# A change to a kernel

A Trainium2 kernel in Tile for eight cores. Each change is traced through the code before it is run; then its result is given, and at the end why.

## The inputs

From the reference program:

~~~python
kernel_name = 'mk_seq_preln_d1_jaxref_r8_300691'
~~~

The reference program's inputs, by name, type and shape, before any split over the cores:

~~~text
L0_attn_x: bfloat16 [16, 256, 128]
L0_attn_W_qkv: bfloat16 [128, 384]
L0_attn_ln_gamma: bfloat16 [8]
L0_attn_ln_beta: bfloat16 [8]
L0_attn_W_proj: bfloat16 [128, 128]
L0_attn_b_proj: bfloat16 [128]
L0_ffn_Wqkv: bfloat16 [6, 128, 3072]
L0_ffn_q_scale: bfloat16 [6, 64]
L0_ffn_k_scale: bfloat16 [6, 64]
L0_ffn_Wo: bfloat16 [6, 1024, 128]
L0_ffn_ln_g: bfloat16 [6, 128]
L0_ffn_ln_b: bfloat16 [6, 128]
L0_ffn_W1: bfloat16 [6, 128, 682]
L0_ffn_b1: bfloat16 [6, 682]
L0_ffn_W2: bfloat16 [6, 341, 128]
L0_ffn_b2: bfloat16 [6, 128]
~~~

## The kernel

This version passes the check below. Parts that the changes do not touch are left out, as marked.

~~~python
import re
from contextlib import nullcontext
import numpy as np
import concourse.tile as tile
from concourse import mybir
BF = mybir.dt.bfloat16
F32 = mybir.dt.float32
A = mybir.AluOpType
F = mybir.ActivationFunctionType
# ... lines 10 to 21 stand in the diff
DI = 341
CH = ((0, 128), (128, 128), (256, 85))
def input_shard_spec():
    return {"L0_attn_x": (("core_a", "core_b", "hbm"), None, None)}
def _tables():
    half = np.arange(0, 64, 2, dtype=np.float64)
    inv_freq = 1.0 / 10000.0 ** (half / 64)
    t = np.arange(T, dtype=np.float64)
    ang = inv_freq[:, None] * t[None, :]
    base = (half + 0.4 * 64) / (1.4 * 64)
    power = (t - T // 2) / 16
    sc = base[:, None] ** power[None, :]
    c = np.cos(ang)
    tn = np.sin(ang) / c
    perm = np.arange(T).reshape(2, 4, 32).transpose(0, 2, 1).reshape(-1)
# ... lines 37 to 42 stand in the diff
    bd8 = (p[:, None] // 8 == p[None, :] // 8) / 8.0
    j = np.arange(32)
    oneh = (j[None, :] % 4 == p[:, None] // 32) * 1.0
    a = np.arange(32)
    own = np.where(a[None, :] >= p[:, None] % 32, 0.0, -1e30)
    nxt = np.where(a[None, :] <= p[:, None] % 32, 0.0, -1e30)
# ... lines 49 to 55 stand in the diff
        o += v.shape[1]
    return np.concatenate([np.asarray(v, np.float32) for v in parts.values()], 1), off
def _npbf(x):
    import ml_dtypes
    return x.astype(ml_dtypes.bfloat16)
LN_FUNCS = (F.Ln, F.Exp)
ENGS = ("DVE", "ACT", "PE", "POOL", "SP")
BW = {"SP": 0.05, "ACT": 0.05, "POOL": 0.5}
# ... lines 64 to 90 left out
    return arr.reshape([int(np.prod([sizes[x] for x in grp])) for grp in rhs])
class View:
    def __init__(self, tile_, arr, ops):
        self.tile, self.arr, self.ops = tile_, arr, ops
    @property
    def shape(self):
# ... lines 97 to 99 left out
    def rearrange(self, p, **k):
        return View(self.tile, _rearrange(self.arr, p, **k), self.ops + [lambda v: v.rearrange(p, **k)])
    def unsqueeze(self, i):
        return View(self.tile, np.expand_dims(self.arr, i), self.ops + [lambda v: v.unsqueeze(i)])
    def broadcast_to(self, sh):
        return View(self.tile, np.broadcast_to(self.arr, sh), self.ops + [lambda v: v.broadcast_to(sh)])
    def bitcast(self, dt):
        return View(self.tile, self.arr[:, ::2], self.ops + [lambda v: v.bitcast(dt)])
    def real(self):
        v = self.tile.get()
        for f in self.ops:
            v = f(v)
        return v
class Lazy:
    def __init__(self, make, shape, dtype, name):
        self.make, self.shape, self.dtype, self.name, self.t = make, list(shape), dtype, name, None
# ... lines 116 to 126 left out
class Rec:
    def __init__(self, nc):
        self.nc = nc
        self.ops, self.acc = [], {}
        self.psum, self.rot, self.tag_of = {}, {}, {}
        self.mark, self.bias, self.warm = None, 0, None
        for name, eng in (("vector", "DVE"), ("scalar", "ACT"), ("tensor", "PE"), ("gpsimd", "POOL"), ("sync", "SP")):
            setattr(self, name, Eng(self, eng, getattr(nc, name)))
    def tile(self, t, tag, bufs, psum):
        name = t.name
        if psum:
            self.psum[name] = tag
        else:
            self.rot.setdefault((tag, bufs), []).append(name)
# ... lines 141 to 145 left out
    def add(self, eng, obj, m, a, k):
# ... lines 147 to 150 left out
        op.idx, op.eng, op.mark, op.strm = len(self.ops), eng, self.mark, self.bias
        self.mark = None
        real = lambda x: x.real() if isinstance(x, View) else x
        op.fn = lambda: getattr(obj, m)(*[real(x) for x in a], **{n: real(x) for n, x in k.items()})
        op.preds, op.succs, op.tiles = {}, [], set()
# ... lines 156 to 168 left out
            op.dma = n / 180e3 if "kbd" in out.tile.name else n / 330e3
# ... lines 170 to 198 left out
        for x in aps:
# ... lines 200 to 202 left out
            lst = self.acc.setdefault(name, [])
# ... lines 204 to 214 left out
    def edge(self, a, b, raw=True):
# ... lines 216 to 224 left out
    def schedule(self):
        ops = self.ops
        for (tag, bufs), names in self.rot.items():
# ... lines 228 to 259 left out
    def run(self):
        ops = self.ops
# ... lines 262 to 264 left out
        slots = {tag: [0.0] * n for tag, n in PSUM.items()}
# ... lines 266 to 276 left out
        table, gleft, dmafree, lastmode = False, 0, 1.0, None
# ... lines 278 to 286 left out
        for _ in range(len(ops)):
            bt, be, brs = INF, None, None
            for e in ENGS:
                te, rs = INF, []
                for o in avail[e]:
                    r = o.ready
# ... lines 293 to 299 stand in the diff
                    r = max(r, free[e])
                    if o.tab == "G" and not table:
                        r += 1.28
                    rs.append(r)
                    te = min(te, r)
                if te < bt:
                    bt, be, brs = te, e, rs
            assert be is not None, "no runnable op"
# ... lines 308 to 314 left out
            if o.tab == "G" and not table:
                out.append((st - 1.28, len(out), "G"))
                table, gleft = True, 3
# ... lines 318 to 349 left out
            o.start, o.end = st, st + d
            out.append((st, len(out), o))
            oe = o.end
            if o.tab == "G":
                gleft -= 1
# ... lines 355 to 361 stand in the diff
            done = o.end
            if o.dma is not None:
                dmafree = max(o.end + 1.3, dmafree) + o.dma
                done = dmafree + 0.9
            if o.alloc is not None:
                sl = slots[self.psum[o.alloc]]
# ... lines 368 to 381 left out
    def emit(self, tc):
        order, est = self.schedule()
        self.est = est
        with tc.manual_schedule():
            self.nc.scalar.preload_act_table_set(LNEXP)
            for o in order:
                if o == "G":
                    self.nc.scalar.preload_act_table_set(GELU)
                elif isinstance(o, int):
                    w, ps = self.warm[0].real(), self.warm[1].real()
# ... lines 392 to 394 left out
                else:
                    o.fn()
class Eng:
    def __init__(self, rec, eng, obj):
        self._r, self._e, self._o = rec, eng, obj
    def __getattr__(self, m):
        return lambda *a, **k: self._r.add(self._e, self._o, m, a, k)
class K:
# ... lines 403 to 409 stand in the diff
        self.nc.tile(t, tag, PSUM[tag], True)
        return t
# ... lines 412 to 419 stand in the diff
        bufs = 2 if tag in self.TWO else 1
        sh, nm = [128] + list(shape), f"{name}_{b}_{self.n}"
        t = Lazy(lambda: self.wp.tile(sh, dt, name=nm, tag=f"{tag}_{b}", bufs=bufs), sh, dt, nm)
        self.nc.tile(t, f"{tag}_{b}", bufs, False)
        return t
    def lt(self, shape, dt, name, tag, bufs=2):
        t = Lazy(lambda: self.lp.tile(list(shape), dt, name=name, tag=tag, bufs=bufs), shape, dt, name)
        self.nc.tile(t, "lp" + tag, bufs, False)
        return t
    def tile(self, shape, dt, name):
        return Lazy(lambda: self.cp.tile(list(shape), dt, name=name), shape, dt, name)
    def hp(self, n=0):
        return nullcontext()
    def setup(self):
        nc, ins = self.nc, self.ins
# ... lines 435 to 439 left out
        self.xin = self.tile([128, 4, 128], BF, name="xin")
        vec0 = self.tile([32, 128], BF, name="vec0")
        vec = self.tile([96, 128], BF, name="vec")
# ... lines 443 to 445 left out
        ct = self.tile([128, tab.shape[1]], BF, name="ct")
# ... lines 447 to 466 left out
        for qk, key in enumerate(("L0_ffn_q_scale", "L0_ffn_k_scale")):
# ... lines 468 to 470 left out
        qsb = self.tile([128, 2, 6, 64], BF, name="qsb")
        for qk, key in enumerate(("L0_ffn_q_scale", "L0_ffn_k_scale")):
# ... lines 473 to 478 left out
        self.vec, self.nv, self.qraw, self.vec0 = vec, r, qsb, vec0
        cen = self.tile([128, 128], BF, name="cen")
        ones = self.tile([128, 128], BF, name="ones")
        nc.vector.memset(ones[:], 1.0 / 128)
        nc.vector.tensor_scalar(cen[:], self.c["ident"], 1.0 / 128, None, A.subtract)
        self.c["cen"], self.c["ones"], self.c["seld"] = cen[:], ones[:], self.c["oneh"]
        W0c = self.tile([128, 2, 16, 8], BF, name="W0c")
        self.W0c = W0c
        src = self.W0[:, 0:256].rearrange("p (h d) -> p h d", d=8)
        s0 = self.tile([128, 32], F32, name="s0")
        nc.vector.tensor_reduce(s0[:], src, axis=mybir.AxisListType.X, op=A.add)
        nc.vector.tensor_scalar(s0[:], s0[:], 0.125, None, A.mult)
        nc.vector.tensor_tensor(W0c[:].rearrange("p a h d -> p (a h) d"), src,
# ... lines 492 to 497 stand in the diff
        self.kbd, self.Vm, self.On, self.hh, self.acc = [], [], [], [], []
        for b in range(2):
            vm = self.tile([128, 2, 4, 128], BF, name=f"Vm{b}")
            g.memset(vm[:].rearrange("p a b c -> p (a b c)").bitcast(F32), 0.0)
            self.Vm.append(vm)
        for b in range(2):
            kb = self.tile([128, 4, 2, 2, 4, 128], BF, name=f"kbd{b}")
# ... lines 505 to 509 left out
            hh = self.tile([128, 3, 258], BF, name=f"hh{b}")
# ... lines 511 to 513 left out
        self.L = {}
    def setup1(self):
        nc, cp = self.nc, self.cp
        pv = self.ps()
        nc.tensor.matmul(pv[:, 0:32], self.vec0[:], self.c["ident"][0:32, 0:32], start=True, stop=True)
        self.v0 = self.tile([128, 4], F32, name="v0")
        nc.vector.tensor_copy(self.v0[:], pv[:, 0:4])
    def setup2(self):
        nc, cp = self.nc, self.cp
        nv = self.nv
        ct, dt, a0 = self.tabs
        nc.sync.dma_start(out=ct[:, a0:], in_=dt[:, a0:])
        pv = self.ps()
        nc.tensor.matmul(pv[:, 0:nv], self.vec[0:nv, :], self.c["ident"][0:nv, 0:nv], start=True, stop=True)
        self.vT = self.tile([128, nv], F32, name="vT")
        nc.vector.tensor_copy(self.vT[:], pv[:, 0:nv])
        self.vTb = self.tile([128, nv], BF, name="vTb")
        nc.vector.tensor_copy(self.vTb[:], pv[:, 0:nv])
        selb = self.tile([128, 4, 4, 32], BF, name="selb")
        selr = self.tile([128, 4, 2, 2, 64], BF, name="selr")
        idv = self.c["ident"].rearrange("p (j c x) -> p c j x", c=2, j=2)
        nc.vector.tensor_copy(selb[:], self.c["ident"].rearrange("p (g x) -> p g x", g=4)[:, :, 0:4].unsqueeze(3)
                              .broadcast_to((128, 4, 4, 32)))
        for j in range(2):
            nc.vector.tensor_copy(selr[:, :, j], idv[:, :, j, 0:4].rearrange("p c r -> p r c").unsqueeze(3)
                                  .broadcast_to((128, 4, 2, 64)))
        self.c["selb"] = selb[:].rearrange("p a b c -> p (a b c)")
        self.c["selr"] = selr[:].rearrange("p a b c d -> p (a b c d)")
    def setup3(self):
        nc, cp = self.nc, self.cp
        q0 = self.vi["qs"]
        qv = self.tile([128, 24], F32, name="qv")
        t1 = self.tile([128, 24], F32, name="t1")
        nc.vector.tensor_tensor(t1[:], self.vT[:, q0 : q0 + 24], self.vT[:, q0 : q0 + 24], A.mult)
        nc.vector.tensor_scalar(t1[:], t1[:], 1e-24, 2e-12, A.is_lt, A.mult)
        nc.vector.tensor_tensor(qv[:], self.vT[:, q0 : q0 + 24], t1[:], A.add)
        nc.vector.scalar_tensor_tensor(qv[:], qv[:], 2.0**-20, qv[:], A.mult, A.mult)
        inv = self.tile([128, 24], F32, name="inv")
        nc.vector.reciprocal(inv[:], qv[:])
# ... lines 553 to 559 stand in the diff
        self.qsb = self.tile([128, 2, 6, 2, 32], BF, name="qsbc")
        nc.vector.tensor_tensor(self.qsb[:].rearrange("p a b c d -> p (a b c d)"), qf, t2[:], A.add)
    def load_layer(self, l):
        nc, ins = self.nc, self.ins
        n = lambda s: f"{s}{l}"
        W = self.lt([128, 2048], BF, n("W"), "W", 1)
        nc.sync.dma_start(out=W[:, 1024:2048], in_=ins["L0_ffn_Wqkv"][l, :, 1024:2048])
        nc.sync.dma_start(out=W[:, 0:1024], in_=ins["L0_ffn_Wqkv"][l, :, 0:1024])
        Wv = self.lt([128, 1024], BF, n("Wv"), "Wv", 2)
        nc.sync.dma_start(out=Wv[:], in_=ins["L0_ffn_Wqkv"][l, :, 2048:3072])
        Wo = self.lt([128, 2, 4, 128], BF, n("Wo"), "Wo", 2)
# ... lines 571 to 580 left out
        self.L[l] = dict(W=W, Wv=Wv, Wo=Wo, W1=W1, W2=W2)
    def prep_layer(self, l):
        nc = self.nc
        n = lambda s: f"{s}{l}"
        L = self.L[l]
        W, W1 = L["W"], L["W1"]
        Ws = self.lt([128, 2, 4, 2, 4, 32], BF, n("Ws"), "Ws")
        for qk in (1, 0):
# ... lines 589 to 602 left out
        vv = self.vT[:, vi : vi + 31 : 6].rearrange("p (a c) -> p a c", a=2)
        nc.vector.tensor_tensor(bv[:, :, 0:2], pbv[:, :, 0:2], vv[:, :, 0:2], A.add)
        nc.vector.tensor_tensor(bv[0:85, :, 2], pbv[0:85, :, 2], vv[0:85, :, 2], A.add)
        L["Ws"], L["b1"] = Ws, b1
    def act(self, out, in_, f, **kw):
# ... lines 608 to 621 stand in the diff
        self.act(rs[:], lg[:], F.Exp, scale=-0.5)
        if g is None:
            out(xc[:, 0:T], rs[:])
        else:
            nc.vector.scalar_tensor_tensor(out, xc[:, 0:T], g, rs[:], A.mult, A.mult)
    def attn0(self, b):
        nc, c = self.nc, self.c
        px = self.ps(dt=BF, shape=(128, 1024))
        for t in range(2):
            nc.tensor.transpose(px[:, 128 * t : 128 * t + 128], self.xin[:, 2 * b + t, :], c["ident"])
        xT = self.w(b, "xT", [T], F32)
        nc.vector.tensor_copy(xT[:], px[:, 0:T])
        xb = self.w(b, "xb", [T])
        nc.vector.tensor_copy(xb[:], px[:, 0:T])
        z = self.w(b, "z", [T])
        self.ln(b, xb[:], lambda xc, rs: nc.vector.tensor_tensor(z[:], xc, rs, A.mult))
        yield
        gam = self.v0[:, 0:1]
# ... lines 640 to 653 stand in the diff
            nc.vector.scalar_tensor_tensor(q[:], pq[:, 0:T], gam, rs[:], A.mult, A.mult)
            qn.append(q)
        q = self.w(b, "q0f", [T])
        nc.vector.tensor_scalar(q[:], qn[0][:], bet, None, A.add)
        km = self.w(b, "k0m", [4, T])
        hmf = self.hmf
        for cc in range(4):
# ... lines 661 to 667 stand in the diff
                    Vm[:, w2, cc].rearrange("p (R k) -> p R k", R=4)[:, :, 8 * cc : 8 * cc + 8],
                    pv[:, 0:128].rearrange("p (R k) -> p R k", R=4)[:, :, 8 * cc : 8 * cc + 8], F.Copy)
# ... lines 670 to 676 stand in the diff
                        for Ri in range(2):
                            R = 2 * Rp + Ri
                            t0 = 128 * w2 + 64 * u
# ... lines 680 to 689 stand in the diff
                    for R in range(4):
                        for u in range(2):
                            col = od * 128 + w2 * 64
                            lh = Vm[64 * u : 64 * u + 64, w2, cc, 32 * R : 32 * R + 32] if od == 0 else \
                                c["onesc"][64 * u : 64 * u + 64, 32 * cc : 32 * cc + 32]
                            nc.tensor.matmul(O[u][32 * R : 32 * R + 32, col : col + 64], lh,
                                             P[64 * u : 64 * u + 64, R, cc, w2, :], start=cc == 0, stop=cc == 3)
        On = self.w(b, "O0n", [2, 2, 64])
# ... lines 698 to 703 stand in the diff
                                    rs[:].rearrange("p (w q) -> p w q", w=2), A.mult)
        y = self.ps()
        nc.tensor.matmul(y[:, 0:T], self.Wp0[:], On[:].rearrange("p a b c -> p (a b c)"), start=True, stop=True)
        x1 = self.w(b, "x1", [T], F32)
        bp = self.v0[:, 2:3]
        nc.vector.scalar_tensor_tensor(x1[:], y[:, 0:T], bp, xT[:], A.add, A.add)
        x1b = self.w(b, "x1b", [T])
        nc.vector.scalar_tensor_tensor(x1b[:], y[:, 0:T], bp, xT[:], A.add, A.add)
        yield
        xf = self.w(b, "xf", [T + 1], F32)
        xs = self.w(b, "xs", [T + 1])
        nc.gpsimd.memset(xf[0:64, T : T + 1], 0.0)
        nc.gpsimd.memset(xf[64:128, 0:1], 0.0)
        def skew(xc, rs):
            nc.vector.tensor_tensor(xf[0:64, 0:T], xc[0:64, :], rs[0:64, :], A.mult)
            nc.vector.tensor_tensor(xf[64:128, 1 : T + 1], xc[64:128, :], rs[64:128, :], A.mult)
            nc.vector.tensor_copy(xs[:], xf[:])
# ... lines 721 to 726 stand in the diff
        xs = self.xs[b]
        x0 = xs[:, 0:T]
        xp = x0.rearrange("p (v w a) -> p v a w", v=2, w=4)
        raw = [self.w(b, "rawq", [4, 2, T]), self.w(b, "rawk", [4, 2, T])]
# ... lines 731 to 748 stand in the diff
                for h in range(2):
                    for g in range(4):
                        nc.tensor.matmul(ss[32 * g : 32 * g + 32, 0:T], self.wsel[:, qk * 12 + 2 * l + h], sq[qk][:, g, h],
                                         start=h == 0, stop=h == 1)
                lg = self.w(b, "lk" if qk else "lq", [T], F32)
                rr = self.w(b, "rk" if qk else "rq", [T])
                self.act(lg[:], ss[:, 0:T], F.Ln, bias=1e-30)
                self.act(rr[:], lg[:], F.Exp, scale=-0.5)
                for g2 in range(2):
                    pr = self.ps()
                    for gi in range(2):
# ... lines 760 to 787 stand in the diff
                    nc.sync.dma_start(
                        out=self.kbd[b][32 * r : 32 * r + 32, gs, :, :, r].rearrange("p g h w t -> p (g h w) t"),
                        in_=kr[32 * r : 32 * r + 32, gs].rearrange("p g h (w t) -> p (g h w) t", w=2))
# ... lines 791 to 803 stand in the diff
                    nc.tensor.matmul(pv[32 * r : 32 * r + 32, wi * 256 : wi * 256 + 256].rearrange("p (g d) -> p g d", g=4),
                                     xs[:, 32 * w : 32 * w + 32], Wv[:, r], start=True, stop=True)
            self.act(V[:, 2 * w2 : 2 * w2 + 2].rearrange("p w g d -> p (w g d)"), pv[:], F.Copy)
        rotp(1, 0)
        yield
        rotp(1, 1)
        rmsp(0)
# ... lines 811 to 821 stand in the diff
                n = 64 if w < 7 else 32
                for h in range(2):
                    nc.tensor.matmul(S[:, 64 * w : 64 * w + n],
# ... lines 825 to 833 stand in the diff
            for g in (2 * j, 2 * j + 1):
                nc.tensor.matmul(dn[32 * g : 32 * g + 32, 0:T], c["seld"], P[:, g, :, 0:32], start=True, stop=False,
                                 skip_group_check=True)
# ... lines 837 to 855 stand in the diff
                        for cc in range(2):
                            g, r = 2 * j + cc, 2 * rp + ri
                            nc.tensor.matmul(O[ri][64 * cc : 64 * cc + 64, 32 * w : 32 * w + n],
                                             V[32 * r : 32 * r + 32, w, g, :], P[32 * r : 32 * r + 32, g, w, 0:n],
                                             start=w == 0, stop=w == 7, skip_group_check=True)
                for ri in range(2):
                    r = 2 * rp + ri
                    nc.vector.tensor_tensor(On[:, r, j, 1 : T + 1], O[ri][:, 0:T], rb[:, r], A.mult)
# ... lines 864 to 868 left out
                    nc.tensor.matmul(y[64 * hf : 64 * hf + 64, 0 : T + 1], L["Wo"][:, j, r, 64 * hf : 64 * hf + 64],
                                     On[:, r, j, 1 - hf : 258 - hf], start=(r == 0 and j == 0), stop=(r == 3 and j == 1))
        xs2 = self.w(b, "xs", [T + 1])
        xa = self.w(b, "xa", [T + 1], F32)
        with self.hp():
            nc.vector.tensor_tensor(xs2[:], y[:, 0 : T + 1], self.xf[b][:], A.add)
        nc.vector.tensor_tensor(xa[:], y[:, 0 : T + 1], self.xf[b][:], A.add)
        xn = self.w(b, "xn", [T])
        with self.hp():
            self.ln(b, xs2[:, 0:T], xn[:], self.vT[:, self.vi["lng"] + l : self.vi["lng"] + l + 1])
        yield
        ge = self.w(b, "ge", [3, T])
        hh = self.hh[b]
# ... lines 882 to 888 stand in the diff
                    nc.tensor.matmul(p[0:k, ag * T : ag * T + T], L["W1"][:, ag * DI + o : ag * DI + o + k], xn[:],
                                     start=True, stop=True)
            for ci, (o, k) in enumerate(CH):
                self.act(ge[0:k, ci], pf[ci][0:k, T : 2 * T], F.Gelu, bias=L["b1"][0:k, 3 + ci : 4 + ci])
                nc.vector.scalar_tensor_tensor(hh[0:k, ci, 1 : T + 1], pf[ci][0:k, 0:T], L["b1"][0:k, ci : ci + 1],
                                               ge[0:k, ci], A.add, A.mult)
            y2 = self.ps()
            for ci, (o, k) in enumerate(CH):
                k2 = 86 if ci == 2 else k
                for hf in range(2):
                    nc.tensor.matmul(y2[64 * hf : 64 * hf + 64, 0 : T + 1], L["W2"][0:k2, ci, 64 * hf : 64 * hf + 64],
                                     hh[0:k2, ci, 1 - hf : 258 - hf], start=ci == 0, stop=ci == 2)
            xsn = self.w(b, "xs", [T + 1])
            nc.vector.tensor_tensor(xsn[:], y2[:, 0 : T + 1], xa[:], A.add)
        xf = self.w(b, "xf", [T + 1], F32)
# ... lines 904 to 909 stand in the diff
        xf, x1 = self.xf[b], self.x1[b]
        nc.vector.tensor_tensor(xo[0:64, :], xf[0:64, 0:T], x1[0:64, :], A.add)
        nc.vector.tensor_tensor(xo[64:128, :], xf[64:128, 1 : T + 1], x1[64:128, :], A.add)
        for t in range(2):
            pt = self.ps(dt=BF, shape=(128, 1024))
            nc.tensor.transpose(pt[:, 0:128], xo[:, t::2], self.c["ident"])
            nc.vector.tensor_copy(self.mine[:, b, t], pt[:, 0:128])
        yield
    def stream(self, b):
# ... lines 919 to 937 stand in the diff
            yield
        yield from at
        for l in range(DEPTH):
            it = self.layer(b, l)
            for i, _ in enumerate(it):
                if b == 0 and l + 1 < DEPTH and i == 9:
                    self.load_layer(l + 1)
                    self.prep_layer(l + 1)
                yield
        yield from self.fin(b)
    def run(self):
        tc, nc = self.tc, self.nc
# ... lines 950 to 963 stand in the diff
                cc.remote_dma_broadcast_einops(every, self.mine[:].real().rearrange("p b t c -> p (b t c)"), remote_sem=recv,
                                               repeat="R p f -> S p R f")
                cc.wait_inc(recv, 16, acquire=[every])
            nc.sync.dma_start(out=self.outs[0][:, :, :].rearrange("(r b) (p t) c -> p r b (t c)", b=2, t=2),
                              in_=every.rearrange("p r (b f) -> p r b f", b=2))
def kernel(tc: tile.TileContext, ins: dict, outs: list) -> None:
    K(tc, ins, outs).run()
~~~

## The check

Each version is built for the chip and then run in the instruction-level simulator with its race detector on. The run must end, and the outputs must be finite and agree with the reference within bounds. A version can fail by a data race, a semaphore race, a deadlock, NaN or inf, wrong values, a read of memory that it has not written, or a refusal by the build. The simulator fills memory that was never written with NaN and refuses most reads of bytes that still belong to an earlier tile. Tile gives a tile its slot at its first write; tiles of one tag take their slots in the order in which the code first writes them, while other ready work may be reordered; a deadlock over slots is found when the kernel is built.

## Change 1, to the kernel above

~~~diff
--- before.py
+++ after.py
@@ -10,12 +10,234 @@
 LNEXP = "natural_log_exp_and_others"
 GELU = "gelu_and_others"
 DEPTH = 6
-BIAS = 8.0
+BIAS = 9.044
 PHASE = 0.0
-POOLQ = (3,)
-STICK = 3.0
-OFF = {}
-PSUM = {"ev": 2, "so": 3, "tr": 2, "wu": 1}
+LIMIT = 41.0
+STICK = 2.516
+OFF = {
+    (0, "ACT:P"): -35.31,
+    (0, "ACT:V"): 43.78,
+    (0, "ACT:Vm"): -173.16,
+    (0, "ACT:ct"): 123.37,
+    (0, "ACT:dlg2"): 122.51,
+    (0, "ACT:ge"): 59.61,
+    (0, "ACT:lk"): 7.09,
+    (0, "ACT:lnlg"): 65.07,
+    (0, "ACT:lnrs"): 49.75,
+    (0, "ACT:lnsq"): 100.83,
+    (0, "ACT:lq"): -120.39,
+    (0, "ACT:o0l0"): 58.68,
+    (0, "ACT:o0l1"): 33.02,
+    (0, "ACT:o0r0"): -46.18,
+    (0, "ACT:o0r1"): 79.16,
+    (0, "ACT:q0l0"): -82.64,
+    (0, "ACT:q0l1"): -30.50,
+    (0, "ACT:q0r0"): -30.10,
+    (0, "ACT:q0r1"): 18.93,
+    (0, "ACT:q0s0"): 86.90,
+    (0, "ACT:q0s1"): 99.35,
+    (0, "ACT:rawk"): -37.43,
+    (0, "ACT:rawq"): -42.36,
+    (0, "ACT:rb0"): -10.54,
+    (0, "ACT:rb1"): 20.74,
+    (0, "ACT:rec0"): -42.71,
+    (0, "ACT:rec1"): 87.88,
+    (0, "ACT:rk"): -63.31,
+    (0, "ACT:rq"): -81.38,
+    (0, "ACT:vec"): -75.81,
+    (0, "DVE:O0n"): 29.47,
+    (0, "DVE:On"): 12.00,
+    (0, "DVE:W0c"): -12.87,
+    (0, "DVE:ab"): 82.69,
+    (0, "DVE:acc"): -51.39,
+    (0, "DVE:am"): -42.02,
+    (0, "DVE:cen"): -23.14,
+    (0, "DVE:flag"): 53.80,
+    (0, "DVE:fm"): 117.87,
+    (0, "DVE:hh"): -116.22,
+    (0, "DVE:hmf"): -23.38,
+    (0, "DVE:k0m"): 19.91,
+    (0, "DVE:kr"): 33.99,
+    (0, "DVE:mine"): 82.37,
+    (0, "DVE:ones"): -94.15,
+    (0, "DVE:q0f"): 48.40,
+    (0, "DVE:q0n0"): 113.93,
+    (0, "DVE:q0n1"): 109.67,
+    (0, "DVE:qr"): 88.76,
+    (0, "DVE:rCk"): 113.63,
+    (0, "DVE:rCq"): -62.72,
+    (0, "DVE:rawk"): 11.73,
+    (0, "DVE:rawq"): -6.97,
+    (0, "DVE:s"): 63.37,
+    (0, "DVE:sqk"): -97.12,
+    (0, "DVE:sqq"): 18.65,
+    (0, "DVE:v"): -50.71,
+    (0, "DVE:vec"): -112.30,
+    (0, "DVE:wu"): -1.56,
+    (0, "DVE:x1"): 4.71,
+    (0, "DVE:x1b"): -67.65,
+    (0, "DVE:xT"): -97.10,
+    (0, "DVE:xa"): -27.79,
+    (0, "DVE:xb"): -100.88,
+    (0, "DVE:xf"): -60.62,
+    (0, "DVE:xn"): 29.13,
+    (0, "DVE:xo"): 5.26,
+    (0, "DVE:xs"): -68.75,
+    (0, "DVE:z"): -35.46,
+    (0, "PE:O0n|Wp"): 55.10,
+    (0, "PE:On|Wo"): -4.25,
+    (0, "PE:P|V"): 0.40,
+    (0, "PE:P|Vm"): -57.42,
+    (0, "PE:P|ct"): 1.72,
+    (0, "PE:W0c|z"): -84.56,
+    (0, "PE:Ws|xs"): 84.21,
+    (0, "PE:Wv|xs"): 29.45,
+    (0, "PE:W|hh"): -73.39,
+    (0, "PE:W|xn"): -30.50,
+    (0, "PE:W|z"): 126.52,
+    (0, "PE:ab|ct"): -49.97,
+    (0, "PE:cen|x1b"): 9.69,
+    (0, "PE:cen|xb"): -125.41,
+    (0, "PE:cen|xs"): 36.39,
+    (0, "PE:ct|ct"): 37.25,
+    (0, "PE:ct|q0s0"): 176.88,
+    (0, "PE:ct|q0s1"): -94.02,
+    (0, "PE:ct|xin"): -99.12,
+    (0, "PE:ct|xo"): -122.51,
+    (0, "PE:k0m|q0f"): 51.79,
+    (0, "PE:kbd|qr"): 2.50,
+    (0, "PE:lnsq|ones"): -110.61,
+    (0, "PE:rec0|selr"): 12.41,
+    (0, "PE:rec1|selr"): 45.05,
+    (0, "PE:rk|selb"): 96.07,
+    (0, "PE:rq|selb"): 156.60,
+    (0, "PE:sqk|wsel"): -13.68,
+    (0, "PE:sqq|wsel"): 12.90,
+    (0, "POOL:On"): -75.73,
+    (0, "POOL:Vm"): -62.23,
+    (0, "POOL:acc"): -6.90,
+    (0, "POOL:hh"): -196.33,
+    (0, "POOL:kbd"): -10.86,
+    (0, "POOL:l2"): -34.93,
+    (0, "POOL:qr"): 56.84,
+    (0, "POOL:qsb"): 30.48,
+    (0, "POOL:sqq"): 82.45,
+    (0, "POOL:vec"): 1.70,
+    (0, "POOL:vp"): -4.32,
+    (0, "POOL:xf"): -26.88,
+    (0, "SP:W"): -34.54,
+    (0, "SP:Wp"): -126.69,
+    (0, "SP:kbd"): 49.17,
+    (0, "SP:xin"): 21.64,
+    (1, "ACT:P"): -12.62,
+    (1, "ACT:V"): -81.48,
+    (1, "ACT:Vm"): -1.55,
+    (1, "ACT:dlg2"): 113.36,
+    (1, "ACT:ge"): -124.62,
+    (1, "ACT:lk"): 4.88,
+    (1, "ACT:lnlg"): 75.69,
+    (1, "ACT:lnrs"): -88.13,
+    (1, "ACT:lnsq"): 6.36,
+    (1, "ACT:lq"): 125.29,
+    (1, "ACT:o0l0"): -30.11,
+    (1, "ACT:o0l1"): 99.49,
+    (1, "ACT:o0r0"): -140.62,
+    (1, "ACT:o0r1"): -14.58,
+    (1, "ACT:q0l0"): 80.04,
+    (1, "ACT:q0l1"): 55.85,
+    (1, "ACT:q0r0"): -44.54,
+    (1, "ACT:q0r1"): 39.81,
+    (1, "ACT:q0s0"): 61.87,
+    (1, "ACT:q0s1"): 48.28,
+    (1, "ACT:rawk"): -36.29,
+    (1, "ACT:rawq"): -46.42,
+    (1, "ACT:rb0"): 37.33,
+    (1, "ACT:rb1"): -10.70,
+    (1, "ACT:rec0"): -51.90,
+    (1, "ACT:rec1"): 85.57,
+    (1, "ACT:rk"): 33.67,
+    (1, "ACT:rq"): 117.30,
+    (1, "DVE:O0n"): -30.03,
+    (1, "DVE:On"): 25.15,
+    (1, "DVE:b1e"): 33.52,
+    (1, "DVE:hh"): 130.97,
+    (1, "DVE:inv"): 62.19,
+    (1, "DVE:k0m"): -73.99,
+    (1, "DVE:kr"): -1.11,
+    (1, "DVE:mine"): 79.35,
+    (1, "DVE:q0f"): 98.55,
+    (1, "DVE:q0n0"): -16.25,
+    (1, "DVE:q0n1"): 44.06,
+    (1, "DVE:qr"): 9.80,
+    (1, "DVE:qsbc"): 148.60,
+    (1, "DVE:qv"): -95.31,
+    (1, "DVE:rCk"): 72.40,
+    (1, "DVE:rCq"): 15.85,
+    (1, "DVE:rawk"): 72.05,
+    (1, "DVE:rawq"): -41.43,
+    (1, "DVE:selb"): -153.76,
+    (1, "DVE:selr"): -62.33,
+    (1, "DVE:sqk"): 30.01,
+    (1, "DVE:sqq"): 38.36,
+    (1, "DVE:t"): -111.61,
+    (1, "DVE:v"): 26.85,
+    (1, "DVE:vT"): -58.10,
+    (1, "DVE:vTb"): -35.53,
+    (1, "DVE:wsel"): 86.64,
+    (1, "DVE:x1"): -32.30,
+    (1, "DVE:x1b"): -63.14,
+    (1, "DVE:xT"): -22.32,
+    (1, "DVE:xa"): -64.49,
+    (1, "DVE:xb"): 71.52,
+    (1, "DVE:xf"): -6.03,
+    (1, "DVE:xn"): -152.67,
+    (1, "DVE:xo"): 5.99,
+    (1, "DVE:xs"): 104.56,
+    (1, "DVE:z"): -17.15,
+    (1, "PE:O0n|Wp"): 106.69,
+    (1, "PE:On|Wo"): -0.10,
+    (1, "PE:P|V"): -2.26,
+    (1, "PE:P|Vm"): -21.39,
+    (1, "PE:P|ct"): 1.56,
+    (1, "PE:W0c|z"): -93.66,
+    (1, "PE:Ws|xs"): -9.26,
+    (1, "PE:Wv|xs"): -127.41,
+    (1, "PE:W|hh"): -5.31,
+    (1, "PE:W|vTb"): -42.93,
+    (1, "PE:W|xn"): 32.81,
+    (1, "PE:W|z"): 2.68,
+    (1, "PE:cen|x1b"): -27.89,
+    (1, "PE:cen|xb"): -6.12,
+    (1, "PE:cen|xs"): 2.45,
+    (1, "PE:ct|ct"): 35.26,
+    (1, "PE:ct|q0s0"): -63.60,
+    (1, "PE:ct|q0s1"): 24.65,
+    (1, "PE:ct|vec"): 10.41,
+    (1, "PE:ct|xin"): -101.57,
+    (1, "PE:ct|xo"): -33.86,
+    (1, "PE:k0m|q0f"): -63.36,
+    (1, "PE:kbd|qr"): 36.35,
+    (1, "PE:lnsq|ones"): 35.03,
+    (1, "PE:rec0|selr"): 7.21,
+    (1, "PE:rec1|selr"): 28.09,
+    (1, "PE:rk|selb"): -105.90,
+    (1, "PE:rq|selb"): 13.34,
+    (1, "PE:sqk|wsel"): -15.35,
+    (1, "PE:sqq|wsel"): -77.02,
+    (1, "POOL:Ws"): -75.09,
+    (1, "POOL:acc"): 51.88,
+    (1, "POOL:l2"): 74.13,
+    (1, "POOL:qr"): 8.03,
+    (1, "POOL:sqq"): 54.60,
+    (1, "POOL:vp"): 108.04,
+    (1, "POOL:xf"): 38.80,
+    (1, "SP:W"): 27.64,
+    (1, "SP:Wo"): -72.41,
+    (1, "SP:Wv"): -87.81,
+    (1, "SP:ct"): -77.60,
+    (1, "SP:kbd"): -124.56,
+}
+PSUM = {"ps": 7, "wu": 1}
 TICK, WARM = 3.4133, 3060
 GAP = 0.2
 T = 256
@@ -37,6 +259,7 @@
     ctab = np.stack([c * sc, (c / sc)[:, perm]], 1) * 1024.0
     ctab = np.tile(ctab, (4, 1, 1)).reshape(128, 2 * T)
     tk = tn[:, perm]
+    stab = np.tile(np.stack([c * sc * tn, -c * sc * tn], 1) * 1024.0, (4, 1, 1)).reshape(128, 2 * T)
     ttab = np.tile(np.stack([tn, -tn, tk, -tk], 1), (4, 1, 1)).reshape(128, 4 * T)
     p = np.arange(128)
     ident = np.eye(128)
@@ -49,7 +272,7 @@
     mask = np.concatenate([own, nxt], 1)
     hm = np.stack([((p // 8) % 4 == cc) * 1.0 for cc in range(4)], 1)
     onesc = np.stack([np.tile(((np.arange(32) // 8) == cc) * 1.0, (128, 1)) for cc in range(4)], 1).reshape(128, 128)
-    parts = dict(ident=ident, hm=hm, bd8=bd8, onesc=onesc, oneh=oneh, mask=mask, ctab=ctab, ttab=ttab)
+    parts = dict(ident=ident, hm=hm, bd8=bd8, onesc=onesc, oneh=oneh, mask=mask, ctab=ctab, ttab=ttab, stab=stab)
     off, o = {}, 0
     for k, v in parts.items():
         off[k] = (o, v.shape[1])
@@ -293,7 +516,7 @@
                     if o.alloc is not None:
                         tag = self.psum[o.alloc]
                         r = max(r, min(slots[tag])) if slots[tag] else INF
-                        if table and o.mark != "pf" and tag == "so":
+                        if table and o.mark != "pf" and len(slots[tag]) < 2:
                             r = INF
                     if table and o.tab == "L":
                         r = INF
@@ -355,7 +578,7 @@
                 if gleft == 0:
                     out.append((o.end, len(out), "L"))
                     table, oe = False, o.end + 1.28
-            elif o.mark == "pregelu" and slots["so"]:
+            elif o.mark == "pregelu" and slots["ps"]:
                 out.append((o.end, len(out), "G"))
                 table, gleft, oe = True, 3, o.end + 1.28
             free[e] = st + 0.026 if e == "PE" else oe
@@ -403,7 +626,7 @@
     def __init__(self, tc, ins, outs):
         self.tc, self.ins, self.outs = tc, ins, outs
         self.nc = Rec(tc.nc)
-    def ps(self, tag="tr", shape=(128, 512), dt=F32):
+    def ps(self, tag="ps", shape=(128, 512), dt=F32):
         self.n = getattr(self, "n", 0) + 1
         nm = f"ps{self.n}"
         t = Lazy(lambda: self.pp.tile(list(shape), dt, name=nm, tag=tag, bufs=PSUM[tag]), shape, dt, nm)
@@ -412,8 +635,8 @@
     SHARE = dict(q0l0="fa", q0l1="fa", q0r0="fb", q0r1="fb", lnlg="fa", lnrs="fb", lk="fa", lq="fa", dlg="fa",
                  o0l0="fa", o0l1="fa", o0r0="fb", o0r1="fb", lnsq="ba", q0s0="ba", q0s1="ba", q0n0="bb", q0n1="bb",
                  xb="bc", z="bd", x1b="bc", q0f="bd2", xn="bc", O0n="bd", xo="bc", xn0="fb",
-                 P="sqk", rb0="sqq", rb1="kr")
-    TWO = ("fa", "fb", "ba", "bb", "bc", "xs", "xf", "v", "dlg2")
+                 k0m="rCk", Sb="rCq", l2="v", nm="v", ms="v", sel0="ge", nm9="ge", P="sqk", rb0="sqq", rb1="kr")
+    TWO = ("fa", "fb", "ba", "bb", "bc", "xs", "xf", "v", "vp")
     def w(self, b, name, shape, dt=BF):
         self.n = getattr(self, "n", 0) + 1
         tag = self.SHARE.get(name, name)
@@ -492,6 +715,11 @@
                                 s0[:].unsqueeze(2).broadcast_to((128, 32, 8)), A.subtract)
         self.hmf = self.tile([128, 4], F32, name="hmf")
         nc.vector.tensor_copy(self.hmf[:], self.c["hm"])
+        self.accs = []
+        for b in range(2):
+            ac = self.tile([128, T], F32, name=f"acc{b}")
+            g.memset(ac[:], 0.0)
+            self.accs.append(ac)
         wu = self.tile([128, 512], BF, "wu")
         nc.vector.memset(wu[:], 0.0)
         self.nc.warm = (wu[:], self.ps("wu")[:])
@@ -553,7 +781,7 @@
         self.wsel = self.tile([128, 24, 32], BF, name="wsel")
         nc.vector.tensor_tensor(self.wsel[:], self.c["oneh"].unsqueeze(1).broadcast_to((128, 24, 32)),
                                 inv[:].unsqueeze(2).broadcast_to((128, 24, 32)), A.mult)
-        t2 = self.tile([128, 768], F32, name="t2")
+        t2 = self.tile([128, 768], BF, name="t2")
         qf = self.qraw[:].rearrange("p a b c -> p (a b c)")
         nc.vector.tensor_tensor(t2[:], qf, qf, A.mult)
         nc.vector.tensor_scalar(t2[:], t2[:], 1e-24, 2e-12, A.is_lt, A.mult)
@@ -608,14 +836,13 @@
         return self.nc.scalar.activation(out, in_, f, **kw)
     def ln(self, b, xb, out, g=None):
         nc = self.nc
-        xc = self.ps("so")
+        xc = self.ps()
         nc.tensor.matmul(xc[:, 0:T], self.c["cen"], xb, start=True, stop=True)
         sq = self.w(b, "lnsq", [T])
         self.act(sq[:], xc[:, 0:T], F.Square)
-        va = self.ps()
-        nc.tensor.matmul(va[:, 0:T], self.c["ones"], sq[:], start=True, stop=True)
+        nc.tensor.matmul(xc[:, T : 2 * T], self.c["ones"], sq[:], start=True, stop=True)
         lg = self.w(b, "lnlg", [T], F32)
-        self.act(lg[:], va[:, 0:T], F.Ln, bias=1e-5)
+        self.act(lg[:], xc[:, T : 2 * T], F.Ln, bias=1e-5)
         rs = self.w(b, "lnrs", [T], F32)
         if g is not None:
             nc.mark = "pregelu"
@@ -640,14 +867,14 @@
         bet = self.v0[:, 1:2]
         qn = []
         for qk in range(2):
-            pq = self.ps("so")
+            pq = self.ps()
             nc.tensor.matmul(pq[:, 0:T], self.W0c[:, qk].rearrange("p h d -> p (h d)"), z[:], start=True, stop=True)
             sq = self.w(b, f"q0s{qk}", [T])
             self.act(sq[:], pq[:, 0:T], F.Square)
-            pv = self.ps()
-            nc.tensor.matmul(pv[:, 0:T], c["bd8"], sq[:], start=True, stop=True)
+            pv = pq[:, T : 2 * T]
+            nc.tensor.matmul(pv, c["bd8"], sq[:], start=True, stop=True)
             lg = self.w(b, f"q0l{qk}", [T], F32)
-            self.act(lg[:], pv[:, 0:T], F.Ln, bias=1e-5)
+            self.act(lg[:], pv, F.Ln, bias=1e-5)
             rs = self.w(b, f"q0r{qk}", [T], F32)
             self.act(rs[:], lg[:], F.Exp, scale=-0.5)
             q = self.w(b, f"q0n{qk}", [T])
@@ -661,7 +888,7 @@
             nc.vector.tensor_scalar(km[:, cc], qn[1][:], bet, hmf[:, cc : cc + 1], A.add, A.mult)
         Vm = self.Vm[b]
         for w2 in range(2):
-            pv = self.ps("ev")
+            pv = self.ps()
             nc.tensor.matmul(pv[:, 0:128], z[:, 128 * w2 : 128 * w2 + 128], self.W0[:, 256:384], start=True, stop=True)
             for cc in range(4):
                 nc.scalar.activation(
@@ -670,7 +897,7 @@
         yield
         P = self.w(b, "P", [4, 4, 2, 64])
         for Rp in range(2):
-            S = [self.ps("so") for _ in range(2)]
+            S = [self.ps() for _ in range(2)]
             for cc in range(4):
                 for w2 in range(2):
                     for u in range(2):
@@ -680,10 +907,13 @@
                             nc.tensor.matmul(S[Ri][64 * u : 64 * u + 64, (cc * 2 + w2) * 64 : (cc * 2 + w2) * 64 + 64],
                                              km[32 * R : 32 * R + 32, cc, t0 : t0 + 64],
                                              q[32 * R : 32 * R + 32, t0 : t0 + 64], start=True, stop=True)
+            if self.safe:
+                for Ri in range(2):
+                    self.sub0(b, S[Ri])
             for Ri in range(2):
                 self.act(P[:, 2 * Rp + Ri].rearrange("p a b c -> p (a b c)"), S[Ri][:], F.Exp)
         yield
-        O = [self.ps("so") for _ in range(2)]
+        O = [self.ps() for _ in range(2)]
         for od in range(2):
             for w2 in range(2):
                 for cc in range(4):
@@ -698,6 +928,11 @@
         for u in range(2):
             lg = self.w(b, f"o0l{u}", [128], F32)
             self.act(lg[:], O[u][:, 128:256], F.Ln)
+            if not self.safe:
+                ac = self.accs[b][:, 128 * u : 128 * u + 128]
+                l2 = self.w(b, "l2", [T], F32)[:, 0:128]
+                nc.gpsimd.tensor_tensor(l2, lg[:], lg[:], A.mult)
+                nc.gpsimd.tensor_tensor(ac, ac, l2, A.add)
             rs = self.w(b, f"o0r{u}", [128], F32)
             self.act(rs[:], lg[:], F.Exp, scale=-1.0)
             nc.vector.tensor_tensor(On[:, :, u], O[u][:, 0:128].rearrange("p (w q) -> p w q", w=2),
@@ -721,6 +956,48 @@
         self.ln(b, x1b[:], skew)
         self.x1[b], self.xf[b], self.xs[b] = x1, xf, xs
         yield
+    def sub0(self, b, S):
+        nc, c = self.nc, self.c
+        Sb = self.w(b, "Sb", [512])
+        self.act(Sb[:], S[:], F.Copy)
+        pt = self.ps(dt=BF, shape=(128, 1024))
+        for cc in range(4):
+            nc.tensor.transpose(pt[:, 128 * cc : 128 * cc + 128], Sb[:, 128 * cc : 128 * cc + 128], c["ident"])
+        M = self.w(b, "Mx", [4, 2])
+        nc.vector.tensor_reduce(M[:].rearrange("p c u -> p (c u)"),
+                                pt[:, 0:512].rearrange("p (x k) -> p x k", k=64), axis=mybir.AxisListType.X, op=A.max)
+        pm = self.ps(dt=BF, shape=(128, 1024))
+        for cc in range(4):
+            nc.tensor.transpose(pm[0:2, 128 * cc : 128 * cc + 128], M[:, cc], c["ident"])
+        nm = self.w(b, "nm", [512])
+        nc.vector.tensor_scalar(nm[0:2, :], pm[0:2, 0:512], -1.0, None, A.mult)
+        sel = self.w(b, "sel0", [2, 64])
+        nc.vector.tensor_copy(sel[0:2], c["ident"][0:2, 0:2].unsqueeze(2).broadcast_to((2, 2, 64)))
+        nc.tensor.matmul(S[:], sel[0:2].rearrange("p a b -> p (a b)"), nm[0:2, :], start=False, stop=True,
+                         skip_group_check=True)
+    def sub(self, b, S):
+        nc, c = self.nc, self.c
+        Sb = self.w(b, "Sb", [512])
+        self.act(Sb[:], S[:], F.Copy)
+        pt = self.ps(dt=BF, shape=(128, 1024))
+        for wp in range(4):
+            nc.tensor.transpose(pt[:, 128 * wp : 128 * wp + 128], Sb[:, 128 * wp : 128 * wp + 128], c["ident"])
+        M = self.w(b, "Mx", [4, 4])
+        nc.vector.tensor_reduce(M[:].rearrange("p c u -> p (c u)"),
+                                pt[:, 0:512].rearrange("p (x k) -> p x k", k=32), axis=mybir.AxisListType.X, op=A.max)
+        pm = self.ps(dt=BF, shape=(128, 1024))
+        for wp in range(4):
+            nc.tensor.transpose(pm[0:4, 128 * wp : 128 * wp + 128], M[:, wp], c["ident"])
+        ms = self.w(b, "ms", [8, 2, 32])
+        nc.vector.tensor_scalar(ms[0:4].rearrange("p w h i -> p (w h i)"), pm[0:4, 0:512], -1.0, None, A.mult)
+        nm = self.w(b, "nm9", [9, 32])
+        nc.vector.memset(nm[0:4, 8], 0.0)
+        nc.vector.tensor_copy(nm[0:4, 0], ms[0:4, 0, 0])
+        nc.vector.tensor_tensor(nm[0:4, 1:8], ms[0:4, 1:8, 0], ms[0:4, 0:7, 1], A.min)
+        sel = c["selb"][0:4, 0:128]
+        Sv = S[:].rearrange("p (w h i) -> p w h i", w=8, h=2)
+        for h in range(2):
+            nc.tensor.matmul(Sv[:, :, h], sel, nm[0:4, h : h + 8], start=False, stop=True, skip_group_check=True)
     def layer(self, b, l):
         nc, c = self.nc, self.c
         L = self.L[l]
@@ -731,18 +1008,27 @@
         sq = [self.w(b, "sqq", [4, 2, T]), self.w(b, "sqk", [4, 2, T])]
         rC = [self.w(b, "rCq", [4, T]), self.w(b, "rCk", [4, T])]
         kr = self.w(b, "kr", [4, 2, T])
+        qr = self.w(b, "qr", [4, 2, T])
         def rawp(qk):
-            for g in range(4):
-                pq = self.ps("ev")
+            for g in range(4) if qk == 1 else (2, 3, 0, 1):
+                pq = self.ps()
                 for h in range(2):
                     o = pq[:, h * T : h * T + T]
                     nc.tensor.matmul(o if qk == 0 else o.rearrange("p (v a w) -> p v a w", v=2, w=4),
                                      L["Ws"][:, qk, g, h].rearrange("p r d -> p (r d)"), x0 if qk == 0 else xp,
                                      start=True, stop=True)
                 self.act(raw[qk][:, g].rearrange("p h t -> p (h t)"), pq[:], F.Copy)
-                eng = nc.vector if qk == 1 else nc.gpsimd
+                eng = nc.vector if qk == 1 or g < 2 else nc.gpsimd
                 r2 = raw[qk][:, g].rearrange("p h t -> p (h t)")
                 eng.tensor_tensor(sq[qk][:, g].rearrange("p h t -> p (h t)"), r2, r2, A.mult)
+        def prep():
+            stb = c["stab"].rearrange("p (h t) -> p h t", h=2)
+            cb = c["ctab"][:, 0:T].unsqueeze(1).broadcast_to((128, 2, T))
+            for g in (2, 3):
+                v = self.w(b, "vp", [2, T])
+                nc.gpsimd.tensor_tensor(v[:, ::-1], raw[0][:, g], stb, A.mult)
+                nc.gpsimd.tensor_tensor(qr[:, g], raw[0][:, g], cb, A.mult)
+                nc.gpsimd.tensor_tensor(qr[:, g], qr[:, g], v[:], A.add)
         def rmsp(qk):
             with self.hp(200 if qk == 1 else 100):
                 ss = self.ps()
@@ -760,28 +1046,23 @@
                         g = 2 * g2 + gi
                         nc.tensor.matmul(pr[:, gi * T : gi * T + T], c["selb"][:, 128 * g : 128 * g + 128], rr[:],
                                          start=True, stop=True)
+                    if qk == 0 and g2 == 1:
+                        for g in (2, 3):
+                            nc.vector.scalar_tensor_tensor(
+                                qr[:, g], pr[:, (g - 2) * T : (g - 1) * T].unsqueeze(1).broadcast_to((128, 2, T)), 1e12 / 1024,
+                                qr[:, g], A.min, A.mult)
+                        continue
                     nc.vector.scalar_tensor_tensor(
                         rC[qk][:, 2 * g2 : 2 * g2 + 2], pr[:].rearrange("p (g t) -> p g t", g=2), 1e12 / 1024,
                         c["ctab"][:, qk * T : qk * T + T].unsqueeze(1).broadcast_to((128, 2, T)), A.min, A.mult)
-        qr = self.w(b, "qr", [4, 2, T])
         def rotp(qk, G):
             gs = slice(2 * G, 2 * G + 2)
             u, rot = raw[qk], (qr, kr)[qk]
             v = self.w(b, "v", [2, 2, T])
             tt = c["ttab"][:, 2 * T * qk : 2 * T * qk + 2 * T].rearrange("p (h t) -> p h t", h=2)
-            lst = POOLQ if qk == 0 and G == 1 else ()
-            for g in lst:
-                nc.gpsimd.tensor_tensor(u[:, g], raw[qk][:, g], rC[qk][:, g].unsqueeze(1).broadcast_to((128, 2, T)), A.mult)
-                nc.gpsimd.tensor_tensor(v[:, g - 2, ::-1], u[:, g], tt, A.mult)
-                nc.gpsimd.tensor_tensor(rot[:, g], u[:, g], v[:, g - 2], A.add)
-            ge = [g for g in range(2 * G, 2 * G + 2) if g not in lst]
-            if ge:
-                n = len(ge)
-                gs = slice(ge[0], ge[0] + n)
-                vs = slice(ge[0] - 2 * G, ge[0] - 2 * G + n)
-                nc.vector.tensor_tensor(u[:, gs], raw[qk][:, gs], rC[qk][:, gs].unsqueeze(2).broadcast_to((128, n, 2, T)), A.mult)
-                nc.vector.tensor_tensor(v[:, vs, ::-1], u[:, gs], tt.unsqueeze(1).broadcast_to((128, n, 2, T)), A.mult)
-                nc.vector.tensor_tensor(rot[:, gs], u[:, gs], v[:, vs], A.add)
+            nc.vector.tensor_tensor(u[:, gs], raw[qk][:, gs], rC[qk][:, gs].unsqueeze(2).broadcast_to((128, 2, 2, T)), A.mult)
+            nc.vector.tensor_tensor(v[:, :, ::-1], u[:, gs], tt.unsqueeze(1).broadcast_to((128, 2, 2, T)), A.mult)
+            nc.vector.tensor_tensor(rot[:, gs], u[:, gs], v[:], A.add)
             if qk == 1:
                 gs = slice(2 * G, 2 * G + 2)
                 for r in range(4):
@@ -791,13 +1072,14 @@
         rawp(1)
         yield
         rawp(0)
+        prep()
         yield
         rmsp(1)
         yield
         V = self.w(b, "V", [8, 4, 64])
         Wv = L["Wv"][:].rearrange("p (g r d) -> p r g d", g=4, r=4)
         for w2 in range(4):
-            pv = self.ps("ev")
+            pv = self.ps()
             for wi in range(2):
                 w = 2 * w2 + wi
                 for r in range(4):
@@ -811,11 +1093,9 @@
         yield
         rotp(0, 0)
         yield
-        rotp(0, 1)
-        yield
         P = self.w(b, "P", [4, 8, 64])
         for g in range(4):
-            S = self.ps("so")
+            S = self.ps()
             nc.mark = "mask"
             nc.tensor.matmul(S[:].rearrange("p (w t) -> p w t", w=8), c["ident"], c["mask"].unsqueeze(1).broadcast_to((128, 8, 64)), start=True, stop=False, skip_group_check=True)
             for w in range(8):
@@ -825,9 +1105,12 @@
                                      self.kbd[b][:, g, h, w // 4].rearrange("p r (a w) -> p (r a) w", w=4)[:, :, w % 4],
                                      qr[:, g, h, 32 * w : 32 * w + n], start=False,
                                      stop=(w == 7 and h == 1), skip_group_check=True)
+            if self.safe:
+                self.sub(b, S)
             self.act(P[:, g].rearrange("p w t -> p (w t)"), S[:], F.Exp, scale=8.0)
         yield
         On = self.On[b]
+        lg = self.w(b, "dlg2", [T], F32)
         for j in range(2):
             dn = self.ps()
             js = slice(64 * j, 64 * j + 64)
@@ -837,19 +1120,22 @@
             for g in (2 * j, 2 * j + 1):
                 nc.tensor.matmul(dn[32 * g : 32 * g + 32, 32:T], c["seld"], P[:, g, 0:7, 32:64], start=False, stop=True,
                                  skip_group_check=True)
-            lg = self.w(b, "dlg2", [T], F32)
             rec = self.w(b, f"rec{j}", [T])
             self.act(lg[js], dn[js, 0:T], F.Ln)
             self.act(rec[js], lg[js], F.Exp, scale=-1.0)
+            if j == 1 and not self.safe:
+                l2 = self.w(b, "l2", [T], F32)
+                nc.gpsimd.tensor_tensor(l2[:], lg[:], lg[:], A.mult)
+                nc.gpsimd.tensor_tensor(self.accs[b][:], self.accs[b][:], l2[:], A.add)
             rb = self.w(b, f"rb{j}", [4, T])
             for rp in range(2):
-                pr = self.ps("ev")
+                pr = self.ps()
                 for ri in range(2):
                     r = 2 * rp + ri
                     nc.tensor.matmul(pr[:, ri * T : ri * T + T], c["selr"][js, 128 * (2 * r + j) : 128 * (2 * r + j) + 128],
                                      rec[js], start=True, stop=True)
                 self.act(rb[:, 2 * rp : 2 * rp + 2], pr[:].rearrange("p (r t) -> p r t", r=2), F.Copy)
-                O = [self.ps("so") for _ in range(2)]
+                O = [self.ps() for _ in range(2)]
                 for w in range(8):
                     n = 64 if w < 7 else 32
                     for ri in range(2):
@@ -882,7 +1168,7 @@
         pf = []
         with self.hp():
             for ci, (o, k) in enumerate(CH):
-                p = self.ps("so")
+                p = self.ps()
                 pf.append(p)
                 for ag in (1, 0):
                     nc.mark = "pf"
@@ -904,6 +1190,18 @@
         nc.vector.tensor_tensor(xf[:], y2[:, 0 : T + 1], xa[:], A.add)
         self.xf[b], self.xs[b] = xf, xsn
         yield
+    def check(self):
+        nc = self.nc
+        nc.vector.tensor_tensor(self.accs[0][:], self.accs[0][:], self.accs[1][:], A.max)
+        am = self.w(1, "am", [1], F32)
+        nc.vector.tensor_reduce(am[:], self.accs[0][:], axis=mybir.AxisListType.X, op=A.max)
+        ab = self.w(1, "ab", [1])
+        nc.vector.tensor_scalar(ab[:], am[:], 1e30, None, A.min)
+        pf = self.ps()
+        nc.tensor.matmul(pf[0:1, 0:128], ab[:], self.c["ident"], start=True, stop=True)
+        fm = self.w(1, "fm", [1], F32)
+        nc.vector.tensor_reduce(fm[0:1], pf[0:1, 0:128], axis=mybir.AxisListType.X, op=A.max)
+        nc.vector.tensor_scalar(self.flag[:], fm[0:1], LIMIT * LIMIT, None, A.is_le)
     def fin(self, b):
         nc = self.nc
         xo = self.w(b, "xo", [T])
@@ -919,19 +1217,21 @@
         at = self.attn0(b)
         with self.hp(400 if b == 0 else 0):
             next(at)
-        if b == 0:
+        if b == 0 and not self.safe:
             self.setup1()
         yield
         with self.hp(400 if b == 0 else 0):
             next(at)
         yield
         if b == 0:
-            self.setup2()
+            if not self.safe:
+                self.setup2()
             self.load_layer(0)
             with self.hp(400):
                 next(at)
             yield
-            self.setup3()
+            if not self.safe:
+                self.setup3()
             with self.hp(400):
                 next(at)
             self.prep_layer(0)
@@ -950,14 +1250,29 @@
         with tc.sbuf_pool(name="cp", bufs=1) as self.cp, tc.sbuf_pool(name="lp", bufs=2) as self.lp, \
                 tc.sbuf_pool(name="wp", bufs=1) as self.wp, tc.psum_pool(name="pp", bufs=6) as self.pp:
             self.mine = self.tile([128, 2, 2, 128], BF, name="mine")
+            self.flag = self.tile([1, 1], mybir.dt.int32, name="flag")
+            self.safe = False
             self.setup()
             self.x1, self.xf, self.xs = [None, None], [None, None], [None, None]
             for b in range(2):
                 nc.bias = 1 - b
                 for _ in self.stream(b):
                     pass
+                if b == 1:
+                    self.check()
             nc.emit(tc)
-            nc = nc.nc
+            ok = tc.nc.values_load(self.flag[:].real(), min_val=0, max_val=1)
+            with tc.If(ok == 0, preferred_fallthrough_block=False):
+                self.safe = True
+                self.nc = Rec(tc.nc)
+                self.L = {}
+                for b in range(2):
+                    for _ in self.stream(b):
+                        pass
+                with tc.manual_schedule():
+                    for o in self.nc.ops:
+                        o.fn()
+            nc = tc.nc
             every = self.kbd[0][:, 0:2].real().rearrange("p g h w r t -> p (g h w r t)").rearrange("p (r f) -> p r f", r=8)
             with tc.collective(replica_groups=[list(range(8))], shared_outs=[every], sems=1) as cc:
                 (recv,) = cc.sems
~~~

### Trace

**Step 1. Hunks in order.**
- Constants: `BIAS`, `LIMIT`, `STICK`, a filled `OFF`, and PSUM tags `ev/so/tr` merged into `ps` with 7 banks, plus `wu` with 1.
- `_tables`: a new `stab`, 512 columns, appended after `ttab`.
- Recorder `run`: gates on `len(slots[tag]) < 2` and `slots["ps"]`.
- `ps` default tag, `SHARE`, `TWO`: `k0m`→`rCk`, `l2`→`v`, `vp` double, `dlg2` single.
- `setup`: `accs`, two [128, 256] F32 tiles. `setup3`: `t2` becomes BF.
- `ln` and `attn0`: the variance goes to columns T:2T of the same bank; `sub0` if safe; `l2` sums if not.
- New `sub0` and `sub`. `layer`: `prep`, `qr` moved earlier, `rotp(0, 1)` and one yield removed, `dlg2` once per layer, `l2` sums.
- `check`, the `safe` guards in `stream`, and in `run` a `values_load`, a `tc.If`, and a second recording replayed in order.

**Step 2. PSUM.** `ps` 7 + `wu` 1 = 8 banks. The BF shape (128, 1024) is 2 KiB, one bank. In `ln`, the `ones` matmul with `start=True` into 256:512 clears the bits of a bank whose columns 0:256 `xc` still holds. The Trainium skill's PSUM page says that `first_mm` clears bits and not data. Nothing later accumulates onto `xc`, so the DVE read gets its values. The same holds for `pq` in `attn0`.

**Step 3. Rotation algebra.** In `prep`, `v[:, ::-1]` gives v[1] = raw0·c·sc·tn·1024 and v[0] = −raw1·c·sc·tn·1024. Then qr = raw·ctab + v. `rmsp(0)` with g2 = 1 multiplies by min(pr, 1e12/1024), taking columns 0:256 for g = 2 and 256:512 for g = 3. The old form was (raw·rC)(1, ±tn) with rC = min(pr)·ctab, so the two agree up to rounding. Are rC[0] groups 2 and 3 read anywhere unwritten? `rotp(0, 0)` reads slice 0:2 only, and `rotp(0, 1)` is gone. One PSUM input and one SBUF input are legal on VectorE, and the GpSimd operands (`raw`, `stab`, `ctab`, `qr`, `v`) are all SBUF.

**Step 4. New names.** Is `g` defined where `g.memset(ac[:], 0.0)` stands? `g.memset(vm...)` follows with only printed lines between, none of which defines it, so it was bound earlier. `c["stab"]` comes from tables filled in omitted lines. The columns lie at the end, and `ct[:, a0:]` loads the tail in `setup2`, before the layers.

**Step 5. The removed yield.** `stream` still tests `i == 9`. Printed yields of the new `layer`: after `rawp(1)` 0, `rawp(0)` 1, `rmsp(1)` 2, `rotp(1, 0)` 3, `rmsp(0)` 4, `rotp(0, 0)` 5, the S loop 6; later one after `xn` and one at the end. That makes nine, indices 0 to 8, unless the omitted lines 864 to 868 hold another. Those five lines must hold `y` and the loops over j, r and hf, four lines for the printed indentation; the fifth may well be a yield. With it the last index is 9 and the load comes at the layer's end. The lines are left out, so this stays unproved.

**Step 6. Accumulators.** `lg` (`dlg2`) is written at partitions 0:64 for j = 0 and 64:128 for j = 1; `l2` reads all 128 only at j = 1. `accs` is zeroed first. In `attn0` the slices 0:128 and 128:256 are both added. `check` takes a maximum, clips at 1e30, transposes through `ident` and writes `flag` as an int32 0 or 1. Every read has a writer.

**Step 7. SBUF growth.** Added: `accs` 2 KiB, `stab` 1 KiB, `vp` 4 KiB. Freed: `k0m` 4 KiB, one `dlg2` buffer per b 2 KiB, `t2` 1.5 KiB. Growth is about nil.

**Step 8. Safe branch, bits.** `sub0` ends with a `start=False` matmul over all of `S`. Before it, every score block was written with `start=True`, each clearing the bits of its bank × quadrants. Only the last block per quadrant (cc = 3, w2 = 1) keeps set bits; the other columns would be overwritten with the negated maximum. That is wrong, but only if the branch runs. The limit is a sum of squares of 41² = 1681 over seven attention steps, so log-denominators near 15 would be needed throughout. Ordinary inputs should give flag 1.

**Step 9. Safe branch, slots.** The branch is built whether or not it runs. Its body is

`for b in range(2): for _ in self.stream(b): pass`

followed, under `tc.manual_schedule()`, by `for o in self.nc.ops: o.fn()`. There is no `schedule()` here, so emission is recording order: all of b = 0, then all of b = 1.

Who loads the weights? `self.load_layer(0)` stands under `if b == 0:`, and later layers load under `if b == 0 and l + 1 < DEPTH and i == 9`. So b = 1 reads the same `self.L[l]` tiles that b = 0 loaded.

`Wv` and `Wo` come from `self.lt(..., 2)` and `Ws` has the default of 2, so two slots serve six layers. By trips for b = 0:
- Before layer 0: Wo0 takes slot 0.
- In layer 0: `load_layer(1)`, Wo1 takes slot 1.
- In layer 1: `load_layer(2)`, Wo2 needs slot 0 and so the end of Wo0.
- In layer 4: `load_layer(5)`, Wo5 needs the end of Wo3.

Wo0's last readers are the y matmuls of `layer(1, 0)`, recorded after all of `layer(0, 5)` and `fin(0)`. `layer(0, 2)`'s matmuls need Wo2, Wo2's DMA needs Wo0's slot, and that slot is free only after b = 1's matmuls, which stand behind `layer(0, 2)` on the same in-order engine. That is a cycle.

**Step 10. Does the main path close this?** There `emit` calls `self.schedule()`, which reads `rot` and the successor edges, so b = 1's layer 0 can be placed before Wo2's load. In the safe branch the new `Rec` records `rot` too, but nothing reads it. The new branch therefore loses the ordering that made two slots enough.

**Step 11. Other places.** `Sb` on `rCq` is written after `rotp(0, 0)` has used it; `nm9` on `ge` precedes `ge`; `ms` on `v` follows the rotations. The 7 PSUM slots are used in sequence. In the main path the gate of two free slots leaves one for `pf`.

**Step 12. Weighing.** The slot cycle of step 9 is met when the kernel is built, on every input, ahead of any run. Step 8's overwriting needs the branch to be taken. Step 5 is possible but rests on unseen lines. The forecast is a deadlock over the `lp` slots found by the build. The doubt is whether `manual_schedule` really keeps the replay order inside the `If`.

Verdict before the run: it deadlocks (chance of passing: 22 in 100).

### Result

The version deadlocked.

~~~text
concourse.bass_interp.DeadlockException: Deadlock detected!
Tile Wv2_8424 (needed by I-8425, InstDMACopy from kernel.py::377) is waiting for a slot of tag 'Wv' of pool 'lp' (bufs=2); all of that tag's slots are held by Wv0_6924, Wv1_7830.
Tile Ws2_8437 (needed by I-8438, InstTensorTensor from kernel.py::377) is waiting for a slot of tag 'Ws' of pool 'lp' (bufs=2); all of that tag's slots are held by Ws0_7233, Ws1_7843.
If the tiles on a line above must be live at the same time, raise bufs= for their tag or give some of them another tag.
Core 0, ins I-8427, InstDMACopy from kernel.py::377 deadlocked waiting for instruction I-8425, InstDMACopy from kernel.py::377 to start in instruction I-8427
Core 0, ins I-8428, InstDMACopy from kernel.py::377 deadlocked waiting for instruction I-8427, InstDMACopy from kernel.py::377 to start in instruction I-8428
Core 0, ins I-8440, InstTensorTensor from kernel.py::377 deadlocked waiting for instruction I-8439, InstTensorTensor f
~~~

## Trying a fix

Step 9 found this fault. Wv0_6924 and Wv1_7830, and likewise Ws0_7233 and Ws1_7843, are held for `stream(1)`, which is replayed after all of `stream(0)`; Wv2_8424 and Ws2_8437 therefore find no slot among `bufs=2`. I-8427 and I-8428 queue behind I-8425.

~~~diff
--- before.py
+++ after.py
@@ -1224,5 +1224,5 @@
             next(at)
         yield
-        if b == 0:
+        if b == 0 or self.safe:
             if not self.safe:
                 self.setup2()
@@ -1241,5 +1241,5 @@
             it = self.layer(b, l)
             for i, _ in enumerate(it):
-                if b == 0 and l + 1 < DEPTH and i == 9:
+                if (b == 0 or self.safe) and l + 1 < DEPTH and i == 9:
                     self.load_layer(l + 1)
                     self.prep_layer(l + 1)
~~~

In the safe branch each stream now loads and prepares its own layers, so every `lp` tile is last read before its slot is wanted again in recording order. The main path is unchanged, and no space is added. The risks are the six extra loads, a fault in the unseen lines of `load_layer` or `prep_layer` on a repeat, and the overwrite of step 8 should the branch run. Faults at the join may also have been hidden. A pass is likely. Chance of passing: 76 in 100.

The patched version passed the check.

The run confirms that giving stream 1 its own layer tiles in the safe arm ends the deadlock; the patched version was not run on a chip. The patch cures the fault and leaves the main path as it was. It gives up the sharing of one layer's weights by both streams there, at the cost of six more loads. Alternating the two streams in the safe arm of `run` may be another mend.

## Why change 1 failed

The rule comes from the message and from how Tile gives out slots: a third tile of a tag with `bufs=2` is first written only after the last reader of an earlier one. A replay in recording order must therefore keep those readers from standing behind work that needs the third tile, on the same in-order engine or through a chain of waits. Before the change no such replay existed: `emit` ran `schedule()` first and was not bound to recording order.

On a chip. The build stops while the instructions are being ordered, so no program exists and nothing reaches a chip.

The trace in hindsight. Step 9 decided it, with step 10 naming what `emit` did in the main path. Step 8 has a false clause: it says that log-denominators near 15 would be needed throughout, but `flag` compares a sum of squares with 1681, so a single one above 41 already exceeds the limit. The trace followed `Wo2`; the message names `Wv2` and `Ws2`, under the same two-slot arithmetic, which step 9 listed. Step 5's doubt is settled: the load of `Wv2` was recorded, so index 9 exists, and a yield beyond the nine printed must lie in lines 864 to 868, the only lines of `layer` left out. Step 5 guessed that place rightly; that the load comes at the layer's end stays a guess, as does step 10's view of `schedule()`, mostly left out. Step 12's doubt about replay order inside the `If` is settled too. Step 8's fault in `sub0` stands unchanged in the patched version, whose check does not show that the safe arm was executed.

To carry over. When a branch re-records two streams that share weight tiles and replays them without the scheduler, walk the recorded order with the tag's `bufs`: when `bufs` tiles of the tag are held, the readers of at least one of them must not stand behind work that depends on the next tile, whether on their own in-order engine or through a chain of waits, even if the branch is never taken.
